# A change to a kernel

A Trainium2 kernel in raw Bass. Each change is traced through the code before it is run; then its result is given, and at the end why.

## The inputs

From the reference program:

~~~python
kernel_name = 'mk_hybrid_d1_jaxref_r4_37da21'
~~~

The reference program's inputs, by name, type and shape:

~~~text
L0_attn_a_x: float32 [2, 2048, 256]
L0_attn_a_Wqkv: float32 [256, 192]
L0_attn_a_Wout: float32 [64, 256]
L0_attn_a_bout: float32 [256]
L0_attn_b_Wq: float32 [256, 256]
L0_attn_b_bq: float32 [256]
L0_attn_b_Wk: float32 [256, 256]
L0_attn_b_bk: float32 [256]
L0_attn_b_Wv: float32 [256, 256]
L0_attn_b_bv: float32 [256]
L0_attn_b_Wo: float32 [256, 256]
L0_attn_b_bo: float32 [256]
L0_ffn_ln_gamma: float32 [256]
L0_ffn_ln_beta: float32 [256]
L0_ffn_abel_w: float32 [256, 256]
L0_ffn_abel_b: float32 [256]
L0_ffn_moe_gate_w: float32 [256, 8]
L0_ffn_moe_gate_b: float32 [8]
L0_ffn_ew1: float32 [8, 256, 512]
L0_ffn_eb1: float32 [8, 512]
L0_ffn_ew2: float32 [8, 512, 256]
L0_ffn_eb2: float32 [8, 256]
L0_ffn_gens: float32 [3, 256, 256]
L0_ffn_gc_w: float32 [512, 1]
L0_ffn_gc_b: float32 [1]
~~~

## The kernel

This version passes the check below. Parts that the changes do not touch are left out, as marked.

~~~python
from collections import namedtuple
from contextlib import ExitStack
import concourse.bass as bass
from concourse import mybir
F32, F32R, BF16, I32 = mybir.dt.float32, mybir.dt.float32r, mybir.dt.bfloat16, mybir.dt.int32
ACT, ALU, AX = mybir.ActivationFunctionType, mybir.AluOpType, mybir.AxisListType
P = 128
EPS = 1e-5
BANK = 512
LOWEST = -3.0e38
Stage = namedtuple("Stage", "sync gpsimd vector scalar tensor norm early_rows turn_rows statistics")
def build(nc, d, out):
    B, N, C = d["L0_attn_a_x"].shape
    HD = d["L0_attn_a_Wout"].shape[0]
    E, _, H = d["L0_ffn_ew1"].shape
    NROT = d["L0_ffn_gens"].shape[0]
    HEADS = 8
    DH = HD // HEADS
    T = B * N
    NT = T // P
    BT = N // P
    KC = C // P
    HC = H // P
    GT = BANK // P
    NG = NT // GT
    SLOTS = 2 * T // P + E - 1
    REGION = T + P
    CW = C + 2
    WORK = 7168
# ... lines 30 to 34 left out
    with ctx:
# ... lines 36 to 38 left out
        def sem(name):
            taken.append(nc.alloc_semaphore(name))
            return taken[-1]
# ... lines 42 to 58 left out
        ew2 = sb("ew2", [P, HC, E, C])
# ... lines 60 to 73 left out
        ident = sb("ident", [P, P])
# ... lines 75 to 91 left out
        work = sb("work", [P, WORK])
        bank = ctx.enter_context(nc.psum_tensor("bank", [P, 8, BANK], F32))
        xg = nc.dram_tensor("slots_in", (E * REGION + P, CW), F32).ap()
        yg = nc.dram_tensor("results", (2 * T + 2 * P * DUMPS, CW), F32).ap()
        low1 = nc.dram_tensor("low1", (E, P, KC * H), F32).ap()
        low2 = nc.dram_tensor("low2", (E, P, HC * C), F32).ap()
# ... lines 98 to 103 stand in the diff
                self.flat, self.at = flat, 0
            def take(self, *shape, dt=F32, rows=P):
                n = 1
                for s in shape:
                    n *= s
                w = n if dt in (F32, I32) else (n + 1) // 2
                v = self.flat[0:rows, self.at:self.at + w]
                self.at += w
                assert self.at <= self.flat.shape[1], self.at
                if dt != F32:
                    v = v.bitcast(dt)
                if len(shape) == 2:
                    v = v.rearrange("p (a b) -> p a b", a=shape[0])
                if len(shape) == 3:
                    v = v.rearrange("p (a b c) -> p a b c", a=shape[0], b=shape[1])
                return v
# ... lines 120 to 123 left out
        wqkv = flat(ab)[:, NT * C - KC * 3 * HD:].rearrange("p (c n) -> p c n", c=KC)
# ... lines 125 to 130 stand in the diff
            return bank[:, b:b + n, :].rearrange("p a b -> p (a b)")
        def copy(eng, o, i, scale=1.0):
            return eng.activation(o, i, ACT.Copy, scale=scale)
        def raised(eng, o, i):
            return eng.activation(o, i, ACT.Copy, bias=1.0)
        def weights():
            a = Arena(flat(xh))
# ... lines 138 to 170 left out
            w_small, w_ew, w_gens, w_proj = sem("w_small"), sem("w_ew"), sem("w_gens"), sem("w_proj")
            zero_ok, zeroed = sem("zero_ok"), sem("blank_tile")
            consts, iotas, order = sem("consts"), sem("iotas"), sem("pool_order")
            drift_ok, ew1_ps, ew1_ok, abw_ps, rows_ok = sem("drift"), sem("ew1_ps"), sem("ew1_centred"), sem("abw_ps"), sem("bias_rows")
            dve = sem("dve_order")
            g_mx, g_row, g_top, g_all, A_ok, AT_ps, AT_ok = sem("g_mx"), sem("g_row"), sem("g_top"), sem("g_all"), sem("A_ok"), sem("AT_ps"), sem("AT_ok")
            horner_ps, X_ok, s_ok = sem("horner_ps"), sem("X_ok"), sem("s_ok")
            A2_ps, A2_ok, A3_ps, A3_ok, A3T_ps, A3T_ok = (sem("A2_ps"), sem("A2_ok"), sem("A3_ps"), sem("A3_ok"),
                                                          sem("A3T_ps"), sem("A3T_ok"))
            poly_ok, b_ok = sem("poly_ok"), sem("b_ok")
            sq_T, ET_ok, sq_Y = sem("sq_T"), sem("ET_ok"), sem("sq_Y")
            rot_T, rot_TS, rot_Y, rot_ok = sem("rot_T"), sem("rot_TS"), sem("rot_Y"), sem("rot_ok")
            eb2_T, eb2_TS, eb2_Y = sem("eb2_T"), sem("eb2_TS"), sem("eb2_Y")
            at_ps, at_ok, vb_ok = sem("at_ps"), sem("at_ok"), sem("vb_ok")
            POLY = 4
# ... lines 186 to 189 left out
            with nc.Block() as block:
# ... lines 191 to 400 left out
                def _(pe):
# ... lines 402 to 436 left out
                    done = NROT * (POLY - 1)
# ... lines 438 to 489 left out
        def after(eng, semaphore, value):
            if not isinstance(value, int) or value >= 1:
                eng.wait_ge(semaphore, value)
        class Norm:
            def __init__(self, name, arena, ring=2):
# ... lines 495 to 502 left out
                self.var_ok, self.arg_ok, self.root_ok = sem(name + "_var"), sem(name + "_arg"), sem(name + "_root")
            def statistics(self, v, n, tiles):
# ... lines 505 to 510 left out
                v.tensor_tensor(dif, st[:, :, 1], st[:, :, 4], ALU.subtract).then_inc(self.sums_ok, 1)
# ... lines 512 to 519 left out
            def roots(self, pool, n, many=1):
                u = n % self.ring
                at = slice(u * 2 * GT, (u + many) * 2 * GT)
                pool.wait_ge(self.arg_ok, 2 * (n + many))
                pool.tensor_tensor(self.roots_[:, at], self.args[:, at], mhalf[:, 0:1].to_broadcast([P, many * 2 * GT]), ALU.pow).then_inc(self.root_ok, 1)
        class Order:
            def __init__(self, name):
                self.semaphore, self.count = sem(name), 0
            def count_one(self, ins):
                self.count += 1
                ins.then_inc(self.semaphore, 1)
            def settle(self, eng):
                eng.wait_ge(self.semaphore, self.count)
# ... lines 533 to 538 left out
        either = route.take(2 * SLOTS)
# ... lines 540 to 542 left out
        def context():
# ... lines 544 to 552 left out
            nb_ok, ln_ok, lnT_ps, lnT_ok = sem("a_nb"), sem("a_ln"), sem("a_lnT_ps"), sem("a_lnT")
            kvq_ps, vq_ok, kmax_ok, ksh_ok = sem("a_kvq_ps"), sem("a_vq"), sem("a_kmax"), sem("a_kshift")
            kexp_ok, ksum_ok, k_ok, ctx_ps = sem("a_kexp"), sem("a_ksum"), sem("a_k"), sem("a_ctx_ps")
# ... lines 556 to 562 stand in the diff
            rest1 = [fa.take(KC, H) for _ in range(2)]
            rest2 = [fa.take(HH, C) for _ in range(4)]
            high1_ok, rest1_ok, ew1_ok, rest2_ok = sem("high1"), sem("rest1"), sem("ew1"), sem("rest2")
# ... lines 566 to 592 stand in the diff
                    pool.wait_ge(ones_ok, 1)
# ... lines 594 to 596 left out
                def _(v):
                    def rest_first(e):
                        v.wait_ge(high1_ok, KC * (e + 1))
                        after(v, st1[e % 2], 16 * (e // 2))
                        for c in range(KC):
                            v.tensor_tensor(rest1[e % 2][:, c], ew1[:, c, e, :], high1[e % 2][:, c], ALU.subtract).then_inc(rest1_ok, 1)
                    def rest_second(n):
                        e, hs = half(n)
                        v.wait_ge(fold_ok, n + 1)
                        after(v, st2[n % 4], 16 * (n // 4))
                        v.tensor_tensor(rest2[n % 4], bank[:, FY[n % 2], :].rearrange("p (h c) -> p h c", h=HH), ew2[:, hs, e, :],
                                        ALU.subtract).then_inc(rest2_ok, 1)
# ... lines 609 to 619 left out
                    v.wait_ge(x_in, 16 * 8)
# ... lines 621 to 627 stand in the diff
                            h, u = g - 1, (g - 1) % 2
# ... lines 629 to 635 left out
                            v.tensor_tensor(k4, kps, cols(kmax.rearrange("p (t h) -> p t h", t=GT), DH), ALU.subtract
# ... lines 637 to 639 left out
                            v.wait_ge(ksum_ok, 2 * h + 1)
# ... lines 641 to 647 stand in the diff
                        v.tensor_tensor(cm[b], bank[0:HD, 6, b * HD:(b + 1) * HD], hmask[:], ALU.mult).then_inc(cm_ok, 1)
                @block.scalar
                def _(act):
                    def turn(n):
                        act.wait_ge(fold_T, n + 1)
                        after(act, fold_Y, n - 1)
                        copy(act, ew2T[n % 2].rearrange("p c h -> p (c h)"), bank[:, 2, :]).then_inc(fold_TS, 1)
                    def high_first(e, o, signal):
                        for c in range(KC):
                            copy(act, f32r(o[:, c]), ew1[:, c, e, :]).then_inc(signal, 1)
                    def folded(n):
                        e, hs = half(n)
                        act.wait_ge(fold_Y, n + 1)
                        copy(act, f32r(ew2[:, hs, e, :]), bank[:, FY[n % 2], :].rearrange("p (h c) -> p h c", h=HH)).then_inc(fold_ok, 1)
                    for g in range(NG + 1):
                        if g < NG:
                            u = g % 2
# ... lines 665 to 675 stand in the diff
                            after(act, ctx_ps, h - 1)
                            copy(act, qT[0:HD, h * BANK:(h + 1) * BANK], bank[0:HD, 5, :]).then_inc(vq_ok, 1)
                            act.wait_ge(ksh_ok, h + 1)
# ... lines 679 to 686 stand in the diff
                    for b in range(B):
                        act.wait_ge(m_ps, b + 1)
                        copy(act, ctxm[0:HD, b, :], bank[0:HD, b, 0:C], HD ** -0.5).then_inc(m_ok, 1)
# ... lines 690 to 710 stand in the diff
                            pe.wait_ge(ln_ok, GT * (g + 1))
                            after(pe, lnT_ok, g)
                            for c in range(KC):
                                for t in range(GT):
# ... lines 715 to 721 stand in the diff
                            after(pe, ksh_ok, h)
# ... lines 723 to 727 left out
                            for c in range(KC):
                                last = pe.matmul(bank[0:HD, 5, :], wqkv[:, c, 0:HD], lnT[u][:, c, :],
# ... lines 730 to 737 stand in the diff
                            pe.wait_ge(k_ok, h + 1)
                            pe.wait_ge(vq_ok, 2 * (h + 1))
                            for t in range(GT):
                                last = pe.matmul(bank[0:HD, 6, b * HD:(b + 1) * HD], vs[u][:, t, :],
# ... lines 742 to 749 stand in the diff
        def mixture(r):
            at = T if r == 0 else T - 2 * KC * BANK
            xT = Arena(work[:, at:at + 2 * KC * BANK])
            xT = [xT.take(KC, BANK) for _ in range(2)]
            bias = Arena(work[:, at:at + E * C]).take(E, C)
            a = Arena(work[:, (T + 2 * KC * BANK if r == 0 else SMALL):WORK - ROUTE])
# ... lines 756 to 766 left out
            rt = Arena(work[:, 0:T if r == 0 else at])
            prod = rt.take(C, dt=BF16)
            ones, total = rt.take(NT), rt.take(E)
            done = rt.take(E, dt=I32)
            ntile, tincl, ends = rt.take(E), rt.take(E), rt.take(E)
            cmpn, cmpt, weight = rt.take(E, NT), rt.take(SLOTS, E - 1), rt.take(SLOTS, E - 1)
# ... lines 773 to 778 stand in the diff
            xr = [x.take(CW) for _ in range(RING)]
            xrT = [rows[:, u, :, 0:KC * P] for u in range(2)]
            hid = [x.take(H) for _ in range(2)]
            hidT = [rows[:, u, :, KC * P:] for u in range(2)]
            yr = [x.take(CW) for _ in range(RING)]
            junk = x.take(C)
# ... lines 785 to 795 stand in the diff
            run_ok, d_ok, ed_ok = s("run"), s("d"), s("ed")
            zab_ok = s("zab")
            lg_ps = s("logits_ps")
            tables_ok, padded, scat = s("tables"), s("padded"), s("scattered")
# ... lines 800 to 814 stand in the diff
                    s("z"), s("ez"), s("gate"), s("y2"), s("xab"), s("y1"), s("x2"), s("stored"))
# ... lines 816 to 819 left out
            TURNS = (SLOTS - 1 - FIRST) // PASS
            HALF = GT // 2
            assert GT == 4
            TAIL = FIRST + TURNS * PASS
# ... lines 824 to 829 stand in the diff
                with eng.Fori(0, TURNS) as i:
                    run([(i * PASS + k, k % RING, i * ROUNDS + k // RING) for k in range(FIRST, FIRST + PASS)])
                run([(j, j % RING, j // RING) for j in range(TAIL, SLOTS)])
            def is_last(j):
                return isinstance(j, int) and j == SLOTS - 1
            def statistics(v, g):
                if r == 0:
                    v.wait_ge(att_ps, g + 1)
                    for h in range(2):
                        x2 = xs[:, g * GT + 2 * h:g * GT + 2 * h + 2, :].rearrange("p t c -> p (t c)")
                        v.tensor_tensor(x2, x2, bank[:, h, :], ALU.add).then_inc(x1_ok, 1)
                    v.wait_ge(x1_ok, 2 * (g + 1))
# ... lines 842 to 856 left out
            def vector(v):
# ... lines 858 to 867 left out
                def choose(g):
# ... lines 869 to 874 left out
                    v.tensor_scalar(xh[:, tiles(g), C + 1], i1, float(E), None, ALU.add).then_inc(rows_ok, 1)
# ... lines 876 to 878 left out
                    v.tensor_tensor(dtop[:, tiles(g)], m2, m1, ALU.subtract).then_inc(d_ok, 1)
# ... lines 880 to 893 left out
                def dense_gate(g):
                    v.wait_ge(gelu_ok, g + 1)
                    for t in range(g * GT, (g + 1) * GT):
# ... lines 897 to 902 stand in the diff
                if r == 0:
# ... lines 904 to 910 left out
                for g in range(NG):
# ... lines 912 to 920 left out
                    if g >= 1:
# ... lines 922 to 927 stand in the diff
                v.tensor_copy(tails, ends).then_inc(tables_ok, 1)
# ... lines 929 to 931 left out
                then(v.tensor_tensor_scan(tincl, ones[:, 0:E], ntile, 0.0, ALU.mult, ALU.add))
                sx = cols(sidx[:], E - 1)
                then(v.tensor_tensor(cmpt, sx, tincl[:, 0:E - 1].unsqueeze(1).to_broadcast([P, SLOTS, E - 1]), ALU.is_ge))
                then(v.tensor_reduce(texpf, cmpt, AX.X, ALU.add))
                v.tensor_copy(texp, texpf).then_inc(tables_ok, 1)
                then(v.tensor_tensor(weight, cmpt, ntile[:, 0:E - 1].unsqueeze(1).to_broadcast([P, SLOTS, E - 1]), ALU.mult))
                then(v.tensor_reduce(row, weight, AX.X, ALU.add))
                then(v.tensor_tensor(row, sidx[:], row, ALU.subtract))
                then(v.tensor_scalar(tf, texpf, float(REGION), float(-E * REGION), ALU.mult, ALU.add))
                then(v.scalar_tensor_tensor(row, row, float(P), tf, ALU.mult, ALU.add))
                then(v.tensor_scalar(used, sidx[:], tincl[:, E - 1:E], None, ALU.is_lt))
# ... lines 943 to 959 stand in the diff
                    b = k % RING
                    after(v, y_st[b], 16 * turn)
# ... lines 962 to 987 stand in the diff
                        results_part(j - 1, (k - 1) % RING, turn if k >= 1 else turn - 1)
                        gate_part(j - 1, k - 1)
                    if not is_last(j):
                        route_back(j + 1, k + 1, turn + (k + 1) // RING)
# ... lines 992 to 1051 left out
            def gpsimd(pool):
# ... lines 1053 to 1065 left out
                pool.wait_ge(tables_ok, TROW)
                pool.wait_ge(padded, 16 * E)
                pool.wait_ge(scat, 16 * 2 * NT)
                def fetch(j):
                    at = pool.value_load(trow[0:1, j:j + 1], min_val=0, max_val=E * REGION)
                    pool.dma_start(xr[j % RING], xg[bass.ds(at, P), :]).then_inc(x_ld[j % RING], 16)
                for j in range(RING):
# ... lines 1073 to 1082 stand in the diff
                def spill(g):
                    sp.wait_ge(res_ok, GT * (g + 1))
# ... lines 1085 to 1087 left out
                def fetch_weights(e):
# ... lines 1089 to 1091 left out
                    sp.dma_start(low1_in[:, e].rearrange("p c h -> p (c h)"), low1[e]).then_inc(low_ld, 16)
                    sp.dma_start(low2_in[:, e].rearrange("p h c -> p (h c)"), low2[e]).then_inc(low_ld, 16)
                    if r == 1:
# ... lines 1095 to 1117 stand in the diff
                for k in range(RING):
                    sp.wait_ge(y_st[k], 16 * len(range(k, SLOTS, RING)))
# ... lines 1120 to 1122 left out
                y = yg[0:2 * T, :].rearrange("(t p k) c -> p t (k c)", p=P, k=2)
# ... lines 1124 to 1126 left out
                if r == 1:
                    o = out.rearrange("b (n p) c -> p (b n) c", p=P)
                    for g in range(NG):
                        sp.wait_ge(x2_ok, 2 * (g + 1))
# ... lines 1131 to 1136 stand in the diff
                        after(act, ab_ps, g - 1)
                        raised(act, xT[g % 2].rearrange("p c n -> p (c n)"), psum(2, 2)).then_inc(xT_ok, 1)
# ... lines 1139 to 1144 left out
                        copy(act, lg[g % 2], logits).then_inc(lg_ok, 1)
                    if g >= 1:
# ... lines 1147 to 1168 stand in the diff
                for g in range(NG + 1) if r == 1 else ():
                    h = g - 1
                    if g >= 1:
                        act.wait_ge(gate_ok, 2 * (h + 1))
                        for t in range(GT):
                            copy(act, res[h % RING][:, t, 1, 0:C], res[h % RING][:, t, 1, 0:C], gw2[h % 2][:, t, 1:2]).then_inc(y2_ok, 1)
# ... lines 1175 to 1177 left out
                    if g >= 1:
                        for t in range(GT):
                            i = h * GT + t
                            copy(act, ab[:, i, :], ab[:, i, :], shut[h % 2][:, t:t + 1]).then_inc(sab_ok, 1)
# ... lines 1182 to 1188 left out
            def tensor(pe):
                def attend(g):
                    after(pe, x1_ok, 2 * g)
                    for t in range(GT):
                        last = pe.matmul(bank[:, t // 2, (t % 2) * C:(t % 2 + 1) * C],
# ... lines 1194 to 1199 stand in the diff
                    return last
                def route(g):
                    pe.wait_ge(xT_ok, g + 1)
                    after(pe, lg_ok, g)
                    for t in range(GT):
                        last = times(logits[:, t, :], g, t, slice(C, C + E))
# ... lines 1206 to 1228 left out
                for g in range(NG + 1):
# ... lines 1230 to 1239 left out
                    if g >= 2:
# ... lines 1241 to 1246 stand in the diff
                pe.wait_ge(xT_ok, NG)
                pe.wait_ge(gelu_ok, NG)
# ... lines 1249 to 1255 stand in the diff
                                         min_val=0, max_val=E - 1)
                def split(o, rows, chunks, high, low, stop):
# ... lines 1258 to 1261 left out
                        last = pe.matmul(o, lo, f32r(high(c)), start=False, stop=(stop and c == chunks[-1]))
# ... lines 1263 to 1289 stand in the diff
                    return split(o, hidT[k % 2], some, lambda c: ew2[:, c, bass.ds(e, 1), :],
                                 lambda c: low2_in[:, bass.ds(e, 1), c, :], some[-1] == HC - 1)
                def down_second(j, k, e):
                    down_part(k, e, range(HC // 2, HC)).then_inc(dn_ps, 1)
# ... lines 1294 to 1319 left out
        def attention(after_it):
# ... lines 1321 to 1354 left out
            at = {x: k for k, x in enumerate(chunks)}
# ... lines 1356 to 1393 left out
            def vector(v):
# ... lines 1395 to 1397 left out
                def gate_in(g):
                    y = y_at[place(g)]
                    v.wait_ge(y_ld[place(g)], 32 * (uses(g) + 1 if place(g) == 0 else 1))
                    small(v.tensor_tensor(zz, y[:, :, :, C], wts[:, tiles(g), :], ALU.mult))
                    settled()
                    small(v.tensor_reduce(z, zz, AX.X, ALU.add))
                    settled()
                    small(v.scalar_tensor_tensor(z, z, gcb[:], zab[:, tiles(g)], ALU.add, ALU.add))
                    settled()
                    v.tensor_scalar(z, z, -87.0, None, ALU.max).then_inc(z_ok, 1)
# ... lines 1408 to 1416 left out
                def gather(g, half):
                    y, a = y_at[place(g)], ab_at[place(g)]
                    some = range(half * GT // 2, (half + 1) * GT // 2)
                    done = 3 * (GT * g + half * GT // 2)
                    for k in range(3):
                        for m, t in enumerate(some):
                            if k >= 1:
                                v.wait_ge(x2_ok, done + (k - 1) * len(some) + m + 1)
# ... lines 1425 to 1440 left out
                def low_keys(g, c):
                    l = g % GB
                    v.wait_ge(khigh_ok, KC * g + c + 1)
                    v.tensor_tensor(f32r(keys[:, l, 1, c]), bank[:, key_bank(g, c), :], keys[:, l, 0, c], ALU.subtract).then_inc(klow_ok, 1)
                def low_queries(g, j):
                    v.wait_ge(qhigh_ok, KC * g + j + 1)
                    v.scalar_tensor_tensor(f32r(queries[:, QUERIES, 1, j]), bank[:, query_bank(g, j), :], qbias[:, j:j + 1], queries[:, QUERIES, 0, j],
                                           ALU.add, ALU.subtract).then_inc(q_ok, 1)
                def low_values(g, h):
                    l, ts = g % GB, slice(h * GT // 2, (h + 1) * GT // 2)
                    v.wait_ge(vhigh_ok, 2 * g + h + 1)
                    v.tensor_tensor(f32r(values[:, l, 1, ts, :].rearrange("p t c -> p (t c)")), bank[:, value_bank(g, h), :],
                                    values[:, l, 0, ts, :].rearrange("p t c -> p (t c)"), ALU.subtract).then_inc(v_ok, 1)
                def low_shares(n, some):
                    for c in range(n % BT // GT + 1)[some]:
# ... lines 1456 to 1458 left out
                        v.tensor_tensor(f32r(shares[:, k % 2, 1, 0:wd]), bank[:, 4 + k % 2, 0:wd], shares[:, k % 2, 0, 0:wd],
                                        ALU.subtract).then_inc(pT_ok, 1)
# ... lines 1461 to 1465 left out
                def finish(n):
# ... lines 1467 to 1469 left out
                    v.wait_ge(inv_ok, n + 1)
# ... lines 1471 to 1480 stand in the diff
                statistics(0)
                gate_in(1)
# ... lines 1483 to 1493 left out
                for n in range(NR + 1):
# ... lines 1495 to 1505 left out
                    elif n < NR:
# ... lines 1507 to 1520 left out
                        if n >= 1:
                            low_shares(n - 1, slice(2, None))
                            if n == NR - 1:
                                v.wait_ge(pT_ps, at[n - 1, (n - 1) % BT // GT] + 1)
# ... lines 1525 to 1618 left out
            def tensor(pe):
# ... lines 1620 to 1669 left out
                def turn(n, c):
                    k = at[n, c]
                    after(pe, pT_ok, k - 1)
                    for q in range(blocks(n, c)):
                        last = pe.transpose(bank[:, 4 + k % 2, q * P:(q + 1) * P],
                                            prob[n % 2][:, (c * GT + q) * P:(c * GT + q + 1) * P], ident[:])
                    last.then_inc(pT_ps, 1)
# ... lines 1677 to 1687 left out
                def weigh_row(n):
                    turned = n % BT // GT + 1
# ... lines 1690 to 1736 left out
        weights()
# ... lines 1738 to 1743 stand in the diff
            @block.sync
# ... lines 1745 to 1789 left out
~~~

## The check

Each version is built for the chip and then run in the instruction-level simulator with its race detector on. The run must end, and the outputs must be finite and agree with the reference within bounds. A version can fail by a data race, a semaphore race, a deadlock, NaN or inf, wrong values, a read of memory that it has not written, or a refusal by the build. The simulator fills memory that was never written with NaN and refuses most reads of bytes that still belong to an earlier tile.

## Change 1, to the kernel above

~~~diff
--- before.py
+++ after.py
@@ -98,6 +98,7 @@
         high2 = nc.dram_tensor("high2", (E, P, HC * C), F32).ap()
         xs_out = nc.dram_tensor("residual", (NG, P, GT * C), F32).ap()
         ab_out = nc.dram_tensor("dense", (NG, P, GT * C), F32).ap()
+        turning = nc.dram_tensor("rotation", (P, KC * C), F32).ap()
         x_in = sem("x_in")
         class Arena:
             def __init__(self, flat):
@@ -125,6 +126,23 @@
         R = flat(xh)[:, 0:KC * C].rearrange("p (c j) -> p c j", c=KC)
         def cols(view, bc):
             return view.unsqueeze(len(view.shape)).to_broadcast(list(view.shape) + [bc])
+        HH = HC // 2
+        FOLDS = E
+        def half(n):
+            return n // 2, slice(n % 2 * HH, (n % 2 + 1) * HH)
+        def turn_half(pe, n, b):
+            e, hs = half(n)
+            for c in range(KC):
+                for h in range(HH):
+                    last = pe.transpose(bank[:, b, (c * HH + h) * P:(c * HH + h + 1) * P],
+                                        ew2[:, hs.start + h, e, c * P:(c + 1) * P], ident[:])
+            return last
+        def fold_half(pe, b, turned, rotation):
+            for h in range(HH):
+                for c in range(KC):
+                    last = pe.matmul(bank[:, b, h * C:(h + 1) * C], turned[:, c, h * P:(h + 1) * P], rotation[:, c, :],
+                                     start=(c == 0), stop=(c == KC - 1))
+            return last
         def f32r(view):
             return view.bitcast(F32R)
         def psum(b, n=1):
@@ -556,7 +574,6 @@
             cm_ok, m_ps, ones_ok, m_ok = sem("a_cm"), sem("a_m_ps"), sem("a_ones"), sem("a_m")
             GB = NG // B
             fa = Arena(flat(xh)[:, KC * C:])
-            HH = HC // 2
             ew2T = [fa.take(KC, HH * P) for _ in range(2)]
             fold_T, fold_TS, fold_Y, fold_ok = sem("fold_T"), sem("fold_TS"), sem("fold_Y"), sem("fold_ok")
             high1 = [fa.take(KC, H) for _ in range(2)]
@@ -566,27 +583,25 @@
             st_high = sem("high2_stored")
             st1 = [sem(f"low1_stored{k}") for k in range(2)]
             st2 = [sem(f"low2_stored{k}") for k in range(4)]
-            half = lambda n: (n // 2, slice(n % 2 * HH, (n % 2 + 1) * HH))
             FY = (3, 7)
-            assert 2 * E == 2 * NG
+            assert FOLDS == NG
             with nc.Block() as block:
                 @block.sync
                 def _(sp):
-                    for n in range(2 * E):
-                        if n % 2 == 0:
-                            e = n // 2
-                            sp.wait_ge(rest1_ok, KC * (e + 1))
-                            sp.dma_start(low1[e], rest1[e % 2].rearrange("p c h -> p (c h)")).then_inc(st1[e % 2], 16)
-                        sp.wait_ge(rest2_ok, n + 1)
-                        sp.dma_start(low2[n // 2][:, n % 2 * HH * C:(n % 2 + 1) * HH * C], rest2[n % 4].rearrange("p h c -> p (h c)")
-                                     ).then_inc(st2[n % 4], 16)
-                        if n % 2:
-                            sp.dma_start(high2[n // 2].rearrange("p (h c) -> p h c", h=HC), ew2[:, :, n // 2, :]).then_inc(st_high, 16)
-                    sp.wait_ge(st_high, 16 * E)
+                    sp.dma_start(turning, R.rearrange("p c j -> p (c j)")).then_inc(st_high, 16)
+                    for e in range(E):
+                        sp.wait_ge(rest1_ok, KC * (e + 1))
+                        sp.dma_start(low1[e], rest1[e % 2].rearrange("p c h -> p (c h)")).then_inc(st1[e % 2], 16)
+                        sp.wait_ge(rest2_ok, e + 1)
+                        sp.dma_start(low2[e // 2][:, e % 2 * HH * C:(e % 2 + 1) * HH * C], rest2[e % 4].rearrange("p h c -> p (h c)")
+                                     ).then_inc(st2[e % 4], 16)
+                        if e % 2:
+                            sp.dma_start(high2[e // 2].rearrange("p (h c) -> p h c", h=HC), ew2[:, :, e // 2, :]).then_inc(st_high, 16)
+                    sp.wait_ge(st_high, 16 * (1 + FOLDS // 2))
                     for k in range(2):
                         sp.wait_ge(st1[k], 16 * E // 2)
                     for k in range(4):
-                        sp.wait_ge(st2[k], 16 * 2 * E // 4)
+                        sp.wait_ge(st2[k], 16 * FOLDS // 4)
                 @block.gpsimd
                 def _(pool):
                     pool.memset(work[HD:HD + 1, 0:T], 1.0).then_inc(ones_ok, 1)
@@ -621,7 +636,7 @@
                     normalise(0)
                     for g in range(NG + 1):
                         if g >= 1:
-                            rest_second(2 * g - 2)
+                            rest_second(g - 1)
                         if g + 1 < NG:
                             normalise(g + 1)
                         if g >= 1:
@@ -641,7 +656,6 @@
                             v.reciprocal(ksum, ksum).then_inc(ksum_ok, 1)
                             v.wait_ge(ksum_ok, 2 * h + 2)
                             v.tensor_tensor(ks[u], ks[u], cols(ksum, DH), ALU.mult).then_inc(k_ok, 1)
-                            rest_second(2 * g - 1)
                             rest_first(g - 1)
                     v.wait_ge(ctx_ps, NG)
                     for b in range(B):
@@ -665,11 +679,9 @@
                             act.wait_ge(lnT_ps, g + 1)
                             after(act, kvq_ps, g - 1)
                             copy(act, lnT[u].rearrange("p c n -> p (c n)"), psum(0, 2)).then_inc(lnT_ok, 1)
-                            turn(2 * g)
+                            turn(g)
                             after(act, rest1_ok, KC * (g - 1))
                             high_first(g, high1[g % 2], high1_ok)
-                        if g >= 1:
-                            folded(2 * g - 1)
                         if g >= 1:
                             h, u = g - 1, (g - 1) % 2
                             act.wait_ge(kvq_ps, h + 1)
@@ -679,8 +691,7 @@
                             copy(act, vs[u], bank[:, 4, :].rearrange("p (t x) -> p t x", t=GT)[:, :, HD:2 * HD]).then_inc(vq_ok, 1)
                             act.activation(ks[u], ks[u], ACT.Exp).then_inc(kexp_ok, 1)
                         if g < NG:
-                            folded(2 * g)
-                            turn(2 * g + 1)
+                            folded(g)
                         if g >= 1:
                             act.wait_ge(rest1_ok, KC * g)
                             high_first(g - 1, ew1[:, :, g - 1, :], ew1_ok)
@@ -690,21 +701,12 @@
                 @block.tensor
                 def _(pe):
                     def turn(n):
-                        e, hs = half(n)
                         after(pe, fold_TS, n)
-                        for c in range(KC):
-                            for h in range(HH):
-                                last = pe.transpose(bank[:, 2, (c * HH + h) * P:(c * HH + h + 1) * P],
-                                                    ew2[:, hs.start + h, e, c * P:(c + 1) * P], ident[:])
-                        last.then_inc(fold_T, 1)
+                        turn_half(pe, n, 2).then_inc(fold_T, 1)
                     def fold(n):
                         pe.wait_ge(fold_TS, n + 1)
                         after(pe, rest2_ok, n - 1)
-                        for h in range(HH):
-                            for c in range(KC):
-                                last = pe.matmul(bank[:, FY[n % 2], h * C:(h + 1) * C], ew2T[n % 2][:, c, h * P:(h + 1) * P],
-                                                 R[:, c, :], start=(c == 0), stop=(c == KC - 1))
-                        last.then_inc(fold_Y, 1)
+                        fold_half(pe, FY[n % 2], ew2T[n % 2], R).then_inc(fold_Y, 1)
                     for g in range(NG + 2):
                         if g < NG:
                             u = g % 2
@@ -715,7 +717,7 @@
                                     last = pe.transpose(bank[:, c, t * P:(t + 1) * P], ln[u][:, t, c * P:(c + 1) * P],
                                                         ident[:])
                             last.then_inc(lnT_ps, 1)
-                            turn(2 * g)
+                            turn(g)
                         if 1 <= g <= NG:
                             h, u = g - 1, (g - 1) % 2
                             pe.wait_ge(lnT_ok, h + 1)
@@ -730,8 +732,7 @@
                                                  start=(c == 0), stop=(c == KC - 1))
                             last.then_inc(kvq_ps, 1)
                         if g < NG:
-                            fold(2 * g)
-                            turn(2 * g + 1)
+                            fold(g)
                         if g >= 2:
                             h, u = g - 2, (g - 2) % 2
                             b = h // GB
@@ -742,8 +743,6 @@
                                                  ks[u].rearrange("p (t h) e -> p t (h e)", t=GT)[:, t, :],
                                                  start=(h % GB == 0 and t == 0), stop=(h % GB == GB - 1 and t == GT - 1), skip_group_check=True)
                             last.then_inc(ctx_ps, 1)
-                        if g < NG:
-                            fold(2 * g + 1)
                     for b in range(B):
                         pe.wait_ge(cm_ok, b + 1)
                         pe.matmul(bank[0:HD, b, 0:C], cm[b], wout[:], start=True, stop=True).then_inc(m_ps, 1)
@@ -773,6 +772,10 @@
             tf, row, used = rt.take(SLOTS), rt.take(SLOTS), rt.take(SLOTS)
             z, gate, shut = ([rt.take(GT) for _ in range(2)] for _ in range(3))
             zz, gw2 = ([rt.take(GT, 2) for _ in range(2)] for _ in range(2))
+            late = Arena(work[:, T - 2304:T])
+            assert rt.at <= T - 2304 or r == 1
+            late_R, late_T = late.take(KC, C), late.take(KC, HH * P)
+            late_rest = [late.take(HH, C) for _ in range(2)]
             RING = 4
             x = Arena(flat(xh))
             x.take(2 * 2 * (KC + HC) * P)
@@ -785,11 +788,15 @@
             back = [x.take(1, dt=I32) for _ in range(RING)]
             spot = [x.take(1) for _ in range(RING)]
             assert RING == DUMPS
+            LATE_FOLDS = 2 * E - FOLDS if r == 0 else 0
             cb = Arena(flat(xh))
             res = [cb.take(GT, 2 * CW).rearrange("p t (k c) -> p t k c", k=2) for _ in range(RING)]
             s = lambda name: sem(f"m{r}_" + name)
             if r == 0:
                 att_ps, x1_ok = s("att_ps"), s("x1")
+                fold_T, fold_TS, fold_Y, fold_ok, rest_ok = s("fold_T"), s("fold_TS"), s("fold_Y"), s("fold"), s("fold_rest")
+                turning_ld, late_high = s("rotation_loaded"), s("late_high_stored")
+                late_st = [s(f"late_low{k}_stored") for k in range(2)]
             nb_ok, xh_ok, res_ok = s("nb"), s("xh"), s("res")
             xT_ps, xT_ok, ab_ps, gelu_ok, lg_ok = s("xT_ps"), s("xT"), s("dense_ps"), s("gelu"), s("logits")
             cnt_ok, rank_ps, pos_ok, slot_ok, rows_ok = (s("cnt"), s("rank_ps"), s("pos"), s("slot"), s("rows"))
@@ -800,15 +807,17 @@
             TAILS, TEXP, TROW, DONE = range(1, 5)
             x_ld = [s(f"x_loaded{k}") for k in range(RING)]
             y_st = [s(f"y_scattered{k}") for k in range(RING)]
-            spot_ok, back_ok, zy_ok = s("spot"), s("back"), s("zy")
-            xrT_ps, xhigh_ok, xrT_ok, up_ps, hid_ok = s("xrT_ps"), s("xhigh"), s("xrT"), s("up_ps"), s("hid")
+            past = r * SLOTS
+            spot_ok, back_ok, zy_ok, y_ok = loop_sems["spot"], loop_sems["back"], loop_sems["zy"], loop_sems["y"]
+            xrT_ps, xhigh_ok, xrT_ok, up_ps, hid_ok = (loop_sems["xrT_ps"], loop_sems["xhigh"], loop_sems["xrT"], loop_sems["up_ps"],
+                                                       loop_sems["hid"])
+            hidT_ps, hhigh_ok, hidT_ok, dn_ps = loop_sems["hidT_ps"], loop_sems["hhigh"], loop_sems["hidT"], loop_sems["down_ps"]
             low_ld = s("weights_loaded")
             bias_ps, bias_ok = s("bias_ps"), s("bias")
             WEIGHTS = 48 if r == 1 else 32
             spilled = [s(f"spilled{k}") for k in range(4)]
             BACK = 32 * NG // 4
             RETURNED = ((xs, xs_out), (ab, ab_out)) if r == 1 else ((xs, xs_out),)
-            hidT_ps, hhigh_ok, hidT_ok, dn_ps, y_ok = s("hidT_ps"), s("hhigh"), s("hidT"), s("down_ps"), s("y")
             if r == 1:
                 y_ld = [(spilled[k], BACK + 32 * NG // 4) for k in range(RING)]
                 z_ok, ez_ok, gate_ok, y2_ok, xab_ok, y1_ok, x2_ok, o_st = (
@@ -824,6 +833,9 @@
             ranks = bank[:, 7, 0:GT * E].rearrange("p (t e) -> p t e", t=GT)
             logits = bank[:, 6 if r == 0 else 1, 0:GT * E].rearrange("p (t e) -> p t e", t=GT)
             tiles = lambda g: slice(g * GT, (g + 1) * GT)
+            def since(eng, semaphore, value):
+                if not isinstance(value, int) or value >= 1:
+                    eng.wait_ge(semaphore, past + value)
             def over_tiles(eng, step=None, run=None):
                 run = run or (lambda tiles: [step(*t) for t in tiles])
                 run([(j, j % RING, j // RING) for j in range(FIRST)])
@@ -897,6 +909,12 @@
                         after(v, zab_ok, t)
                         v.scalar_tensor_tensor(prod, ab[:, t, :], 1.0, gcw[:, 1, :], ALU.mult, ALU.mult,
                                                accum_out=zab[:, t:t + 1]).then_inc(zab_ok, 1)
+                def rest_late(n):
+                    e, hs = half(FOLDS + n)
+                    v.wait_ge(fold_ok, n + 1)
+                    after(v, late_st[n % 2], 16 * (n // 2))
+                    v.tensor_tensor(late_rest[n % 2], bank[:, 1, :].rearrange("p (h c) -> p h c", h=HH), ew2[:, hs, e, :],
+                                    ALU.subtract).then_inc(rest_ok, 1)
                 LATE = {NG // 2: (0,), NG // 2 + 1: (1,), NG // 2 + 2: (2, 3)}
                 assert NG == 8
                 then(v.memset(run[0], 0.0))
@@ -922,6 +940,8 @@
                         locate(g)
                     for h in LATE.get(g, ()):
                         dense_gate(h)
+                    if r == 0 and g == NG - 1:
+                        rest_late(0)
                 v.wait_ge(rank_ps, NG + 1)
                 then(v.tensor_copy(total, bank[:, 6, 0:E]))
                 then(v.tensor_tensor(ends, total, ebase[:], ALU.add))
@@ -943,17 +963,21 @@
                 then(v.tensor_tensor(row, row, used, ALU.mult))
                 then(v.tensor_scalar(row, row, float(E * REGION), None, ALU.add))
                 v.tensor_copy(trow, row).then_inc(tables_ok, 1)
-                v.tensor_scalar(done, tincl, 1.0, None, ALU.max).then_inc(tables_ok, 1)
+                v.tensor_scalar(done, tincl, 1.0, float(past), ALU.max, ALU.add).then_inc(tables_ok, 1)
                 v.wait_ge(ed_ok, 1)
                 then(v.tensor_scalar(wts[:, :, 0], dtop, 1.0, None, ALU.add))
                 then(v.reciprocal(wts[:, :, 0], wts[:, :, 0]))
                 then(v.tensor_tensor(wts[:, :, 1], dtop, wts[:, :, 0], ALU.mult))
                 for g in range(NG // 2, NG):
                     dense_gate(g)
+                    if r == 0:
+                        rest_late(1 + g - NG // 2)
+                for n in range(1 + NG // 2, LATE_FOLDS):
+                    rest_late(n)
                 v.wait_ge(zab_ok, NT)
                 def copy_x(j, k, turn):
-                    v.wait_ge(xhigh_ok, j + 1)
-                    after(v, up_ps, j - 1)
+                    v.wait_ge(xhigh_ok, past + j + 1)
+                    since(v, up_ps, j - 1)
                     q = xrT[k % 2]
                     v.scalar_tensor_tensor(f32r(q[:, 1]), bank[:, k % 2, 0:C], 1.0, q[:, 0], ALU.add, ALU.subtract).then_inc(xrT_ok, 1)
                 def route_back(j, k, turn):
@@ -962,26 +986,26 @@
                     e = texpf[:, j:j + 1] if isinstance(j, int) else texpf[:, bass.ds(j, 1)]
                     v.scalar_tensor_tensor(spot[b], xr[b][:, C + 1:], -2.0 * P * b, xr[b][:, C:C + 1], ALU.max, ALU.add
                                            ).then_inc(spot_ok, 1)
-                    v.wait_ge(spot_ok, j + 1)
+                    v.wait_ge(spot_ok, past + j + 1)
                     v.scalar_tensor_tensor(back[b], xr[b][:, C + 1:], e, spot[b], ALU.not_equal, ALU.add
                                            ).then_inc(back_ok, 1)
                 def results_part(j, k, turn):
                     e = v.value_load(texp[0:1, j:j + 1] if isinstance(j, int) else texp[0:1, bass.ds(j, 1)],
                                      min_val=0, max_val=E - 1)
-                    v.wait_ge(dn_ps, j + 1)
+                    v.wait_ge(dn_ps, past + j + 1)
                     after(v, y_st[k], 16 * turn)
                     v.tensor_tensor(yr[k][:, 0:C], bank[:, 6 + k % 2, 0:C], bias[:, bass.ds(e, 1), :], ALU.add).then_inc(y_ok, 1)
                 def gate_part(j, k):
-                    v.wait_ge(y_ok, j + 1)
-                    after(v, zy_ok, j)
+                    v.wait_ge(y_ok, past + j + 1)
+                    since(v, zy_ok, j)
                     y = yr[k % RING]
                     v.scalar_tensor_tensor(junk, y[:, 0:C], 1.0, gcw[:, 0, :], ALU.mult, ALU.mult,
                                            accum_out=y[:, C:C + 1]).then_inc(zy_ok, 1)
                 def step(j, k, turn):
                     if not is_last(j):
                         copy_x(j + 1, k + 1, turn)
-                    v.wait_ge(hhigh_ok, j + 1)
-                    after(v, dn_ps, j - 1)
+                    v.wait_ge(hhigh_ok, past + j + 1)
+                    since(v, dn_ps, j - 1)
                     q = hidT[k % 2]
                     v.tensor_tensor(f32r(q[:, 1]), bank[:, 4 + k % 2, :], q[:, 0], ALU.subtract).then_inc(hidT_ok, 1)
                     if not isinstance(j, int) or j >= 1:
@@ -1073,10 +1097,10 @@
                     fetch(j)
                 for j in range(SLOTS):
                     if j + RING < SLOTS:
-                        pool.wait_ge(back_ok, j + 1)
+                        pool.wait_ge(back_ok, past + j + 1)
                         fetch(j + RING)
-                    pool.wait_ge(zy_ok, j + 1)
-                    pool.wait_ge(back_ok, j + 1)
+                    pool.wait_ge(zy_ok, past + j + 1)
+                    pool.wait_ge(back_ok, past + j + 1)
                     pool.indirect_dma_start(out=yg, out_offset=bass.IndirectOffsetOnAxis(ap=back[j % RING], axis=0),
                                             in_=yr[j % RING], in_offset=None).then_inc(y_st[j % RING], 16)
             def sync(sp):
@@ -1095,23 +1119,40 @@
                         sp.dma_start(ew2[:, :, e, :], high2[e].rearrange("p (h c) -> p h c", h=HC)).then_inc(low_ld, 16)
                 assert E == NG
                 EARLY = 2
+                def store_fold(n):
+                    e, hs = half(FOLDS + n)
+                    sp.wait_ge(rest_ok, n + 1)
+                    sp.dma_start(low2[e][:, hs.start * C:hs.stop * C], late_rest[n % 2].rearrange("p h c -> p (h c)")).then_inc(late_st[n % 2], 16)
+                    if n % 2:
+                        sp.dma_start(high2[e].rearrange("p (h c) -> p h c", h=HC), ew2[:, :, e, :]).then_inc(late_high, 16)
                 for g in range(NG):
+                    if r == 0 and g == NG // 2 + 1:
+                        sp.wait_ge(att_ps, NG)
+                        sp.dma_start(late_R.rearrange("p c j -> p (c j)"), turning).then_inc(turning_ld, 16)
                     spill(g)
                     if 0 <= g - 3 < EARLY:
                         fetch_weights(g - 3)
+                if r == 0:
+                    store_fold(0)
                 sp.wait_ge(tables_ok, TAILS)
                 for e in range(E):
                     at = sp.value_load(tails[0:1, e:e + 1], min_val=e * REGION, max_val=e * REGION + T)
                     sp.dma_start(xg[bass.ds(at, P), :], zero[:]).then_inc(padded, 16)
+                for n in range(1, LATE_FOLDS):
+                    store_fold(n)
                 sp.wait_ge(x_ld[RING - 1], 16)
+                if r == 0:
+                    sp.wait_ge(late_high, 16 * LATE_FOLDS // 2)
+                    for k in range(2):
+                        sp.wait_ge(late_st[k], 16 * LATE_FOLDS // 2)
                 for e in range(EARLY, E):
                     fetch_weights(e)
                 sp.wait_ge(tables_ok, DONE)
                 for g in range(NG):
                     if g < E - 1:
-                        sp.wait_ge(dn_ps, sp.value_load(done[0:1, g:g + 1], min_val=1, max_val=SLOTS))
+                        sp.wait_ge(dn_ps, sp.value_load(done[0:1, g:g + 1], min_val=past + 1, max_val=past + SLOTS))
                     else:
-                        sp.wait_ge(dn_ps, SLOTS)
+                        sp.wait_ge(dn_ps, past + SLOTS)
                     sp.wait_ge(spilled[g % 4], BACK + 16 * len(RETURNED) * (g // 4))
                     for o, i in RETURNED:
                         sp.dma_start(o[:, tiles(g), :].rearrange("p t c -> p (t c)"), i[g]).then_inc(spilled[g % 4], 16)
@@ -1131,6 +1172,14 @@
                         sp.dma_start(o[:, tiles(g), :], xs[:, tiles(g), :]).then_inc(o_st, 16)
                     sp.wait_ge(o_st, 16 * NG)
             def scalar(act):
+                def turned_late(n):
+                    act.wait_ge(fold_T, n + 1)
+                    after(act, fold_Y, n)
+                    copy(act, late_T.rearrange("p c h -> p (c h)"), bank[:, 0, :]).then_inc(fold_TS, 1)
+                def folded_late(n):
+                    e, hs = half(FOLDS + n)
+                    act.wait_ge(fold_Y, n + 1)
+                    copy(act, f32r(ew2[:, hs, e, :]), bank[:, 1, :].rearrange("p (h c) -> p h c", h=HH)).then_inc(fold_ok, 1)
                 for g in range(NG + 1):
                     if g < NG:
                         act.wait_ge(xT_ps, g + 1)
@@ -1147,22 +1196,28 @@
                         act.wait_ge(ab_ps, g)
                         act.activation(ab[:, tiles(g - 1), :].rearrange("p t c -> p (t c)"), psum(4, 2), ACT.Gelu
                                        ).then_inc(gelu_ok, 1)
+                    if r == 0 and g == NG:
+                        turned_late(0)
+                        folded_late(0)
                 act.wait_ge(d_ok, NG)
                 act.activation(dtop, dtop, ACT.Exp).then_inc(ed_ok, 1)
                 act.wait_ge(bias_ps, 1)
                 copy(act, bias.rearrange("p e c -> p (e c)"), psum(2, 4)).then_inc(bias_ok, 1)
+                for n in range(1, LATE_FOLDS):
+                    turned_late(n)
+                    folded_late(n)
                 def high_x(j, k):
-                    act.wait_ge(xrT_ps, j + 1)
-                    after(act, up_ps, j - 1)
+                    act.wait_ge(xrT_ps, past + j + 1)
+                    since(act, up_ps, j - 1)
                     raised(act, f32r(xrT[k % 2][:, 0]), bank[:, k % 2, 0:C]).then_inc(xhigh_ok, 1)
                 def step(j, k, turn):
-                    act.wait_ge(up_ps, j + 1)
-                    after(act, hidT_ps, j - 1)
+                    act.wait_ge(up_ps, past + j + 1)
+                    since(act, hidT_ps, j - 1)
                     act.activation(hid[k % 2], bank[:, 2 + k % 2, :], ACT.Gelu).then_inc(hid_ok, 1)
                     if not is_last(j):
                         high_x(j + 1, k + 1)
-                    act.wait_ge(hidT_ps, j + 1)
-                    after(act, dn_ps, j - 1)
+                    act.wait_ge(hidT_ps, past + j + 1)
+                    since(act, dn_ps, j - 1)
                     copy(act, f32r(hidT[k % 2][:, 0]), bank[:, 4 + k % 2, :]).then_inc(hhigh_ok, 1)
                 high_x(0, 0)
                 over_tiles(act, step)
@@ -1194,6 +1249,13 @@
                                          qT[:, (g * GT + t) * P:(g * GT + t + 1) * P], ctxm[:, g * B // NG, :],
                                          start=True, stop=True)
                     last.then_inc(att_ps, 1)
+                def turn_late(n):
+                    after(pe, fold_TS, n)
+                    turn_half(pe, FOLDS + n, 0).then_inc(fold_T, 1)
+                def fold_late(n):
+                    pe.wait_ge(fold_TS, n + 1)
+                    after(pe, rest_ok, n)
+                    fold_half(pe, 1, late_T, late_R).then_inc(fold_Y, 1)
                 def times(o, g, t, some):
                     for c in range(KC):
                         last = pe.matmul(o, xT[g % 2][:, c, t * P:(t + 1) * P], abw[:, c, some], start=(c == 0), stop=(c == KC - 1))
@@ -1241,6 +1303,12 @@
                         rank(g - 1)
                     if g == 1:
                         dense(0)
+                if r == 0:
+                    pe.wait_ge(x1_ok, 2 * NG)
+                    pe.wait_ge(turning_ld, 16)
+                    turn_late(0)
+                    fold_late(0)
+                    turn_late(1)
                 pe.wait_ge(run_ok, NG)
                 pe.wait_ge(lg_ok, NG)
                 pe.matmul(bank[:, 6, 0:E], onesb[:], run[NG % 2], start=True, stop=True).then_inc(rank_ps, 1)
@@ -1249,7 +1317,13 @@
                 for e in range(E):
                     last = pe.matmul(bank[:, 2 + e // 2, e % 2 * C:(e % 2 + 1) * C], sel[:, e, :], eb2p[:], start=True, stop=True)
                 last.then_inc(bias_ps, 1)
+                for n in range(1, LATE_FOLDS):
+                    fold_late(n)
+                    if n + 1 < LATE_FOLDS:
+                        turn_late(n + 1)
                 pe.wait_ge(bias_ok, 1)
+                if r == 0:
+                    pe.wait_ge(fold_ok, LATE_FOLDS)
                 pe.wait_ge(tables_ok, TEXP)
                 def expert(j):
                     return pe.value_load(texp[0:1, j:j + 1] if isinstance(j, int) else texp[0:1, bass.ds(j, 1)],
@@ -1263,27 +1337,27 @@
                     return last
                 def turn_x(j, k, turn):
                     pe.wait_ge(x_ld[k % RING], turn * 16 + 16)
-                    after(pe, xrT_ok, j - 1)
+                    since(pe, xrT_ok, j - 1)
                     for c in range(KC):
                         last = pe.transpose(bank[:, k % 2, c * P:(c + 1) * P], xr[k % RING][:, c * P:(c + 1) * P], ident[:])
                     last.then_inc(xrT_ps, 1)
                 def up(j, k, e, load):
                     pe.wait_ge(low_ld, e * WEIGHTS + WEIGHTS)
-                    pe.wait_ge(xrT_ok, j + 1)
-                    after(pe, hid_ok, j - 1)
+                    pe.wait_ge(xrT_ok, past + j + 1)
+                    since(pe, hid_ok, j - 1)
                     o = bank[:, 2 + k % 2, :]
                     split(o, xrT[k % 2], range(KC), lambda c: ew1[:, c, bass.ds(e, 1), :], lambda c: low1_in[:, bass.ds(e, 1), c, :], True
                           ).then_inc(up_ps, 1)
                     return [expert(t) for t in load]
                 def turn_h(j, k):
-                    pe.wait_ge(hid_ok, j + 1)
-                    after(pe, hidT_ok, j - 1)
+                    pe.wait_ge(hid_ok, past + j + 1)
+                    since(pe, hidT_ok, j - 1)
                     for c in range(HC):
                         last = pe.transpose(bank[:, 4 + k % 2, c * P:(c + 1) * P], hid[k % 2][:, c * P:(c + 1) * P], ident[:])
                     last.then_inc(hidT_ps, 1)
                 def down_first(j, k, e):
-                    pe.wait_ge(hidT_ok, j + 1)
-                    after(pe, y_ok, j - 1)
+                    pe.wait_ge(hidT_ok, past + j + 1)
+                    since(pe, y_ok, j - 1)
                     down_part(k, e, range(HC // 2))
                 def down_part(k, e, some):
                     o = bank[:, 6 + k % 2, 0:C]
@@ -1471,10 +1545,10 @@
                     v.wait_ge(pv_ok, weighed(n + 1))
                     v.scalar_tensor_tensor(xs[:, n, :], bank[:, 6, n % 2 * C:(n % 2 + 1) * C], rinv[:, i:i + 1], xs[:, n, :],
                                            ALU.mult, ALU.add).then_inc(x3_ok, 1)
-                gate_in(0)
                 for q in (WA, WVO):
                     v.wait_ge(whigh_ok, q + 1)
                     v.tensor_tensor(f32r(wlow[q][:]), flat(weights_in[q]), whigh[:, WHIGH + q], ALU.subtract).then_inc(wlow_ok, 1)
+                gate_in(0)
                 gate_out(0)
                 gather(0, 0)
                 gather(0, 1)
@@ -1738,6 +1812,8 @@
         context()
         release(1)
         order = Order("v_order")
+        loop_sems = {x: sem("loop_" + x) for x in ("spot", "back", "zy", "y", "xrT_ps", "xhigh", "xrT", "up_ps", "hid", "hidT_ps", "hhigh",
+                                                   "hidT", "down_ps")}
         first, last = mixture(0), mixture(1)
         middle = attention(last)
         with nc.Block() as block:
~~~

### Trace

1. The hunks in order, with T=4096, NG=E=8, GT=4, C=256, KC=2, H=512, HC=4, HH=2, SLOTS=71.
- DRAM `turning` is added.
- `half`, `turn_half`, `fold_half`, `HH` and `FOLDS=8` move to build scope.
- Context: the sync loop, vector, scalar and tensor go from 16 folds to 8. Banks 2, 3 and 7; `fold_*`, `rest2_ok`, `st_high`, `st1`, `st2`.
- Mixture: the `late` arena is `work[:, 1792:4096]`. New r=0 semaphores are `fold_*`, `rest_ok`, `turning_ld`, `late_high` and `late_st`.
- Thirteen loop semaphores become shared `loop_sems`, with `past = r*SLOTS`; `since`; `done` gets an offset.
- `rest_late`, `store_fold`, `turned_late`, `folded_late`, `turn_late` and `fold_late` are added; all but `store_fold` use bank 0 or 1.
- Attention: `gate_in(0)` moves below the `wlow` loop.

2. Context counts. Sync stores `low2[e // 2]` half `e % 2` for e=0..7, so experts 0..3. `st2[e % 4]` gets two increments each, 32, and the wait is `16 * FOLDS // 4` = 32. `st_high` gets 1 (turning) plus e=1,3,5,7, so 80, against `16 * (1 + FOLDS // 2)` = 80. `st1` still gets 64. R is read by DMA while PE also only reads it, and the block cannot end before 80 has arrived. These agree.

3. Does context deadlock with one fold per g?
- g=0: PE does `turn(0)` then `fold(0)`, which waits fold_TS 1. Scalar's `turn(0)` gives it, then `folded(0)` takes fold_Y 1.
- g=1: vector's `rest_second(0)` waits fold_ok 1, already due from scalar g=0. PE `fold(1)` waits fold_TS 2, given by scalar before its kvq wait. Scalar `folded(1)` comes before the wait `rest1_ok, KC * g`, whose producer `rest_first(0)` needs only high1_ok 2.
- g=2: `fold(2)` waits rest2_ok 1, from vector g=1.
- g=8: `rest_second(7)` needs fold_ok 8 from scalar g=7.

No cycle. Bank 3/7 reuse is held by `after(pe, rest2_ok, n - 1)`, and ew2T reuse by fold_Y n-1.

4. Space. `rt` takes 128+32+8+8+24+256+497+497 = 1450, then 213, 24 and 32: 1719, below 1792, so the assert holds. `late` takes 512+512+1024 = 2048 of 2304. Semaphores: 26 become 13, and 9 are added, so fewer are needed.

5. Does the late region overwrite live qT? The context writes qT over `work[..., 0:T]`, and `attend` reads its columns to the last group. The load of late_R follows `sp.wait_ge(att_ps, NG)`, and att_ps rises once per attend, on its last matmul. The Trainium skill states that matmuls complete in program order. late_T is written after fold_T, and late_rest after fold_ok, both later on that chain. Closed.

6. Banks 0 and 1 on entry. `attend` fills them and vector empties them with `x1_ok`, two per g. PE waits `x1_ok, 2 * NG` = 16 before `turn_late(0)`. Bank 0 is then reused after fold_TS n. Bank 1 is reused after rest_ok n, which itself follows fold_ok, so scalar and vector never read it together. Bias uses banks 2 to 5 and totals bank 6. Closed.

7. Late-fold progress.
- Sync at g=5 loads R, then spills groups 5 to 7, then runs `store_fold(0)`.
- PE: `turn_late(0)`, `fold_late(0)`, `turn_late(1)`, then the total and the bias matmuls. Scalar does pair 0 before `d_ok`, so PE is not held. Vector does `rest_late(0)` before waiting rank_ps 9, which PE gives afterwards without needing vector's tables.
- n=1: scalar's `turned_late(1)` follows the bias copy; fold_T 2 is already in. `fold_late(1)` needs rest_ok 1.
- n=2: `fold_late(2)` needs rest_ok 2, given after `dense_gate(4)`. `rest_late(2)` needs late_st[0] 16, from `store_fold(0)`.
- n=3 needs late_st[1] 16, from `store_fold(1)`, which sync issues after the padding.
- n=7 is the last: vector covers 0, then 1..4, then 5..7, so eight in all.

No cycle among the printed lines.

8. Late DRAM. late_high gets n=1,3,5,7 = 64, and each late_st 64; both are awaited before `fetch_weights(2)`. EARLY experts 0 and 1 were stored in context. Experts 4..7 of low2 and high2 are written before any fetch of them. Down reads ew2 after `pe.wait_ge(fold_ok, LATE_FOLDS)`.

9. Leaving bank 1. `turn_x(1)` writes bank 1, and vector's `rest_late(7)` reads it after fold_ok 8. PE waits fold_ok 8, not rest_ok 8, and `since(pe, xrT_ok, j - 1)` is skipped at j=1. Is the read ordered? `up(0)` waits xrT_ok 1, made by vector's `copy_x(0)`, which lies behind `rest_late(7)` in vector's strict FIFO. If PE issues `up(0)` before `turn_x(1)`, the order holds; otherwise it is a collision. The driver that calls these is among the lines left out. Scalar's order in `step` (Gelu j, then `high_x(j + 1)`) fits up first, but does not prove it. Bank 0 for `turn_x(0)` was last read by scalar before fold_ok 8, so it is safe.

10. Shared semaphores. Slots in mixture 0 raise each to 71, and mixture 1 waits at 71 plus its old value. Every printed use is moved: pool's back_ok and zy_ok, sync's dn_ps, vector, scalar and PE. `done` becomes max(tincl,1)+71 for r=1, and the load bounds 72..142 match. y_st and x_ld stay per mixture, and their counts carry no offset. Each shared semaphore keeps a single incrementing engine.

11. r=1: LATE_FOLDS=0 leaves `range(1, 0)` and `range(5, 0)` empty, and the other calls are under `r == 0`. No undefined name is reached.

12. Attention. Vector now waits whigh_ok before producing z_ok. This hangs only if scalar waits z_ok before writing whigh, and scalar's lines are left out. The weight splitting does not depend on the gate in any printed line.

13. No certain fault was found. The riskiest access is `turn_x(1)` on bank 1 against `rest_late(7)`, closed only by `pe.wait_ge(xrT_ok, past + j + 1)` in `up(0)` if that is issued first. Next comes the moved `gate_in(0)`. The forecast is a pass, with a data race as the main alternative.

Verdict before the run: it passes the check (chance of passing: 64 in 100).

### Result

The version passed the check. It also gave the right result on a Trainium2 chip.

## Why change 1 passed

A near version failed with a semaphore race:

~~~text
SemaphoreRace: DVE (I-6239) waits for semaphore $128 m0_folds_stored >= 16, which can be met by SP (I-1676) (incremented it to 16) and also by SP (I-1792) (incremented it to 48): on hardware the wait may pass after either.
~~~

From that version to this one:

~~~diff
--- before.py
+++ after.py
@@ -796,5 +796,6 @@
                 att_ps, x1_ok = s("att_ps"), s("x1")
                 fold_T, fold_TS, fold_Y, fold_ok, rest_ok = s("fold_T"), s("fold_TS"), s("fold_Y"), s("fold"), s("fold_rest")
-                turning_ld, late_st = s("rotation_loaded"), s("folds_stored")
+                turning_ld, late_high = s("rotation_loaded"), s("late_high_stored")
+                late_st = [s(f"late_low{k}_stored") for k in range(2)]
             nb_ok, xh_ok, res_ok = s("nb"), s("xh"), s("res")
             xT_ps, xT_ok, ab_ps, gelu_ok, lg_ok = s("xT_ps"), s("xT"), s("dense_ps"), s("gelu"), s("logits")
@@ -912,5 +913,5 @@
                     e, hs = half(FOLDS + n)
                     v.wait_ge(fold_ok, n + 1)
-                    after(v, late_st, 16 * (n - 1) + 16 * ((n - 1) // 2))
+                    after(v, late_st[n % 2], 16 * (n // 2))
                     v.tensor_tensor(late_rest[n % 2], bank[:, 1, :].rearrange("p (h c) -> p h c", h=HH), ew2[:, hs, e, :],
                                     ALU.subtract).then_inc(rest_ok, 1)
@@ -1122,7 +1123,7 @@
                     e, hs = half(FOLDS + n)
                     sp.wait_ge(rest_ok, n + 1)
-                    sp.dma_start(low2[e][:, hs.start * C:hs.stop * C], late_rest[n % 2].rearrange("p h c -> p (h c)")).then_inc(late_st, 16)
+                    sp.dma_start(low2[e][:, hs.start * C:hs.stop * C], late_rest[n % 2].rearrange("p h c -> p (h c)")).then_inc(late_st[n % 2], 16)
                     if n % 2:
-                        sp.dma_start(high2[e].rearrange("p (h c) -> p h c", h=HC), ew2[:, :, e, :]).then_inc(late_st, 16)
+                        sp.dma_start(high2[e].rearrange("p (h c) -> p h c", h=HC), ew2[:, :, e, :]).then_inc(late_high, 16)
                 for g in range(NG):
                     if r == 0 and g == NG // 2 + 1:
@@ -1142,5 +1143,7 @@
                 sp.wait_ge(x_ld[RING - 1], 16)
                 if r == 0:
-                    sp.wait_ge(late_st, 16 * (LATE_FOLDS + LATE_FOLDS // 2))
+                    sp.wait_ge(late_high, 16 * LATE_FOLDS // 2)
+                    for k in range(2):
+                        sp.wait_ge(late_st[k], 16 * LATE_FOLDS // 2)
                 for e in range(EARLY, E):
                     fetch_weights(e)
~~~

The place most easily broken is the reuse of `late_rest[n % 2]`: vector's `rest_late(n)` overwrites a buffer that the store of fold n-2 may still be reading. `after(v, late_st[n % 2], 16 * (n // 2))` guards it. At n=2 it waits `late_st[0]` >= 16. Only `store_fold(0)` can have raised that semaphore, because `store_fold(2)` needs `rest_ok` 3, which this very instruction produces. n=3 stands the same way on `late_st[1]`. The `high2` stores count on `late_high`, awaited only at its full 64.

The near version put all of these on one semaphore and waited `16 * (n - 1) + 16 * ((n - 1) // 2)`, which is 16 at n=2. By then `store_fold(1)` may have issued its `low2` and `high2` stores, so three DMAs of 16 can be in flight. The message shows it: DVE I-6239 waits `m0_folds_stored` >= 16, which SP I-1676 can meet (to 16) and also SP I-1792 (to 48), likely fold 0's `low2` store and fold 1's `high2` store. The rule comes from the message, and the Trainium skill agrees: DMAs can complete out of order, and it advises one semaphore per in-flight slot.

The trace in hindsight. The forecast was right. Steps 7 and 8 decide it: they recount `late_st[0]` 16 at n=2, `late_st[1]` 16 at n=3 and the final 64s correctly. They check progress and totals, though, and never ask whether another DMA's increment could meet those waits, which is where the near version failed. Steps 9 and 12 rested on left-out lines; the passing run clears the bank 1 race of step 9 in the simulator and the hang feared in step 12. The passing version has neither fault. The correct chip result shows one good run, not that every order is safe.

To carry over. When stores from a two-buffer ring are added, check for each reuse wait which DMAs can be in flight on its semaphore. Where an increment that the wait does not count is ordered neither after the wait nor after the increments it counts, give each buffer its own semaphore, and keep other such stores off it.
